# Splitting the global-context sum and GELU at the end of the focal convolution into an early part and a late part

A Trainium2 kernel in raw Bass, reviewed for correctness before it was run.

## The reference

~~~python
import numpy as np
import jax
import jax.numpy as jnp
def _softmax(x, axis=-1):
    return jax.nn.softmax(x, axis=axis)
def _gelu(x):
    return jax.nn.gelu(x, approximate=True)
def _silu(x):
    return jax.nn.silu(x)
def _sigmoid(x):
    return jax.nn.sigmoid(x)
def _layernorm(x, axis=-1, eps=1e-05):
    m = jnp.mean(x, axis=axis, keepdims=True)
    v = jnp.var(x, axis=axis, keepdims=True)
    return (x - m) / jnp.sqrt(v + eps)
def _scatter_add(tgt, idx, src, axis=0):
    return tgt.at[idx].add(src)
def _segment_sum(src, seg, n):
    return jax.ops.segment_sum(src, seg, n)
kernel_name = 'mk_conv_preact_d4_conv_nhwc128_r2_4ae4ec'
def setup_inputs(seed: int=0):
    np.random.seed(seed)
    _w = jnp.asarray
    def _rec_inputs():
        import jax
        import jax.numpy as jnp
        _gk = jax.random.key(seed)
        x = -0.000125 + 0.9999 * jax.random.normal(jax.random.fold_in(_gk, 1), (32, 32, 32, 64), jnp.float32)
        return x
    x = _rec_inputs()
    def _L0_conv_setup():
        import jax, jax.numpy as jnp
        import numpy as np
        BN_EPS = 1e-05
        key = jax.random.key(seed)
        k1, k2, k3 = jax.random.split(key, 3)
        B, IN, NEST, P2, OUT = (32, 32, 32, 64, 32)
        ini = float(np.sqrt(3.0 / OUT / IN))
        A = jax.random.normal(k1, (B, IN, NEST, P2), dtype=jnp.float32)
        P1 = jax.random.uniform(k2, (NEST, OUT, IN), dtype=jnp.float32, minval=-ini, maxval=ini)
        P3 = jax.random.uniform(k3, (NEST, OUT, IN), dtype=jnp.float32, minval=-ini, maxval=ini)
        gamma = jnp.ones((OUT,), dtype=jnp.float32)
        beta = jnp.zeros((OUT,), dtype=jnp.float32)
        return {'A': A, 'P1': P1, 'P3': P3, 'gamma': gamma, 'beta': beta, 'permutation_size1': NEST, 'permutation_size2': P2, 'BATCH_SIZE': B}
    _L0_conv_all = _L0_conv_setup()
    _L0_conv_in = {k: v for k, v in _L0_conv_all.items() if k in ('P1', 'P3', 'gamma', 'beta')}
    del _L0_conv_all
    def _L1_conv_setup():
        import jax, jax.numpy as jnp
        import numpy as np
        H = 64
        def dense(x, W, b):
            return jax.nn.silu(x @ W + b)
        def mlp2(x, Ws, bs):
            h = dense(x, Ws[0], bs[0])
            return dense(h, Ws[1], bs[1])
        def residual(x, Ws, bs):
            return x + mlp2(x, Ws, bs)
        key = jax.random.key(seed)
        ks = jax.random.split(key, 7)
        B, N = (4, 128)
        scale = 1.0 / np.sqrt(H)
        kemb = jax.random.normal(ks[0], (B, N, N, H), dtype=jnp.float32)
        emb_W = jax.random.normal(ks[1], (3, 2, H, H), dtype=jnp.float32) * scale
        emb_b = jnp.zeros((3, 2, H), dtype=jnp.float32)
        mult_W = jax.random.normal(ks[2], (2, 2, H, H), dtype=jnp.float32) * scale
        mult_b = jnp.zeros((2, 2, H), dtype=jnp.float32)
        out_W = jax.random.normal(ks[3], (2, H, H), dtype=jnp.float32) * scale
        out_b = jnp.zeros((2, H), dtype=jnp.float32)
        return {'kemb': kemb, 'emb_W': emb_W, 'emb_b': emb_b, 'mult_W': mult_W, 'mult_b': mult_b, 'out_W': out_W, 'out_b': out_b}
    _L1_conv_all = _L1_conv_setup()
    _L1_conv_in = {k: v for k, v in _L1_conv_all.items() if k in ('emb_W', 'emb_b', 'mult_W', 'mult_b', 'out_W', 'out_b')}
    del _L1_conv_all
    def _L2_conv_setup():
        import jax
        import jax.numpy as jnp
        import numpy as np
        from jax import lax
        B, L, A, C = (32, 64, 32, 64)
        KT = 3
        key = jax.random.key(seed)
        k1, k2, k3 = jax.random.split(key, 3)
        x = jax.random.normal(k1, (B, L, A, C), dtype=jnp.float32)
        W = jax.random.normal(k2, (C, C, KT, 1), dtype=jnp.float32) * (1.0 / np.sqrt(C * KT))
        b = jax.random.normal(k3, (C,), dtype=jnp.float32) * 0.01
        return {'x': x, 'W': W, 'b': b}
    _L2_conv_all = _L2_conv_setup()
    _L2_conv_in = {k: v for k, v in _L2_conv_all.items() if k in ('W', 'b')}
    del _L2_conv_all
    def _L3_conv_setup():
        import jax, jax.numpy as jnp
        import numpy as np
        B, H, W, C = (16, 48, 48, 64)
        FOCAL_LEVEL = 3
        FOCAL_WINDOW = 3
        FOCAL_FACTOR = 2
        LN_EPS = 0.001
        def dwconv_same(x, k):
            return jax.lax.conv_general_dilated(x, k, window_strides=(1, 1), padding='SAME', dimension_numbers=('NHWC', 'HWIO', 'NHWC'), feature_group_count=x.shape[-1])
        key = jax.random.key(seed)
        ks = jax.random.split(key, 12)
        s = 0.02
        out_f = 2 * C + (FOCAL_LEVEL + 1)
        inp = {'x': jax.random.normal(ks[0], (B, H, W, C), dtype=jnp.float32), 'Wf': jax.random.normal(ks[1], (C, out_f), dtype=jnp.float32) * s, 'bf': jnp.zeros((out_f,), dtype=jnp.float32), 'Wh': jax.random.normal(ks[2], (C, C), dtype=jnp.float32) * s, 'bh': jnp.zeros((C,), dtype=jnp.float32), 'gamma': jnp.ones((C,), dtype=jnp.float32), 'beta': jnp.zeros((C,), dtype=jnp.float32), 'Wp': jax.random.normal(ks[3], (C, C), dtype=jnp.float32) * s, 'bp': jnp.zeros((C,), dtype=jnp.float32)}
        for l in range(FOCAL_LEVEL):
            kk = FOCAL_FACTOR * l + FOCAL_WINDOW
            inp[f'k{l}'] = jax.random.normal(ks[4 + l], (kk, kk, 1, C), dtype=jnp.float32) * s
        return inp
    _L3_conv_all = _L3_conv_setup()
    _L3_conv_in = {k: v for k, v in _L3_conv_all.items() if k in ('Wf', 'bf', 'k0', 'k1', 'k2', 'Wh', 'bh', 'gamma', 'beta', 'Wp', 'bp')}
    del _L3_conv_all
    return {'x': x, 'L0_conv_P1': _L0_conv_in['P1'], 'L0_conv_P3': _L0_conv_in['P3'], 'L0_conv_gamma': _L0_conv_in['gamma'], 'L0_conv_beta': _L0_conv_in['beta'], 'L1_conv_emb_W': _L1_conv_in['emb_W'], 'L1_conv_emb_b': _L1_conv_in['emb_b'], 'L1_conv_mult_W': _L1_conv_in['mult_W'], 'L1_conv_mult_b': _L1_conv_in['mult_b'], 'L1_conv_out_W': _L1_conv_in['out_W'], 'L1_conv_out_b': _L1_conv_in['out_b'], 'L2_conv_W': _L2_conv_in['W'], 'L2_conv_b': _L2_conv_in['b'], 'L3_conv_Wf': _L3_conv_in['Wf'], 'L3_conv_bf': _L3_conv_in['bf'], 'L3_conv_k0': _L3_conv_in['k0'], 'L3_conv_k1': _L3_conv_in['k1'], 'L3_conv_k2': _L3_conv_in['k2'], 'L3_conv_Wh': _L3_conv_in['Wh'], 'L3_conv_bh': _L3_conv_in['bh'], 'L3_conv_gamma': _L3_conv_in['gamma'], 'L3_conv_beta': _L3_conv_in['beta'], 'L3_conv_Wp': _L3_conv_in['Wp'], 'L3_conv_bp': _L3_conv_in['bp']}
def reference(x, L0_conv_P1, L0_conv_P3, L0_conv_gamma, L0_conv_beta, L1_conv_emb_W, L1_conv_emb_b, L1_conv_mult_W, L1_conv_mult_b, L1_conv_out_W, L1_conv_out_b, L2_conv_W, L2_conv_b, L3_conv_Wf, L3_conv_bf, L3_conv_k0, L3_conv_k1, L3_conv_k2, L3_conv_Wh, L3_conv_bh, L3_conv_gamma, L3_conv_beta, L3_conv_Wp, L3_conv_bp):
    import jax
    import jax.numpy as jnp
    def _L0_conv_ref(A, P1, P3, gamma, beta, permutation_size1, permutation_size2, BATCH_SIZE):
        import jax, jax.numpy as jnp
        import numpy as np
        BN_EPS = 1e-05
        A1 = jnp.einsum('noi,bint->bont', P1, A)
        A3 = jnp.einsum('noi,bin->bon', P3, A.mean(-1))
        x = A1 + 0.1 * A3[..., None]
        x = jax.nn.relu(x)
        mean = x.mean(axis=(0, 2, 3), keepdims=True)
        var = x.var(axis=(0, 2, 3), keepdims=True)
        xn = (x - mean) * jax.lax.rsqrt(var + BN_EPS)
        return xn * gamma[None, :, None, None] + beta[None, :, None, None]
    def _L1_conv_ref(kemb, emb_W, emb_b, mult_W, mult_b, out_W, out_b):
        import jax, jax.numpy as jnp
        import numpy as np
        H = 64
        def dense(x, W, b):
            return jax.nn.silu(x @ W + b)
        def mlp2(x, Ws, bs):
            h = dense(x, Ws[0], bs[0])
            return dense(h, Ws[1], bs[1])
        def residual(x, Ws, bs):
            return x + mlp2(x, Ws, bs)
        self_message = mlp2(kemb, emb_W[0], emb_b[0])
        kemb_0 = mlp2(kemb, emb_W[1], emb_b[1])
        kemb_1 = mlp2(kemb, emb_W[2], emb_b[2])
        kemb_multed = jnp.einsum('bikh,bkjh->bijh', kemb_0, kemb_1)
        kemb_multed = residual(kemb_multed, mult_W[0], mult_b[0])
        kemb_multed = residual(kemb_multed, mult_W[1], mult_b[1])
        return residual(self_message * kemb_multed, out_W, out_b)
    def _L2_conv_ref(x, W, b):
        import jax
        import jax.numpy as jnp
        import numpy as np
        from jax import lax
        B, L, A, C = (32, 64, 32, 64)
        KT = 3
        length, n_agents = (x.shape[1], x.shape[2])
        xc = jnp.transpose(x, (0, 3, 1, 2))
        res = xc
        pad_t = (KT - 1) // 2
        y = lax.conv_general_dilated(xc, W, window_strides=(1, 1), padding=[(pad_t, pad_t), (0, 0)], dimension_numbers=('NCHW', 'OIHW', 'NCHW')) + b[None, :, None, None]
        agent_sum = jnp.sum(y, axis=3, keepdims=True)
        time_sum = jnp.sum(y, axis=2, keepdims=True)
        scale = (length + n_agents - 2) ** 0.5
        g = (agent_sum + time_sum - y) / scale
        out = jax.nn.relu(g + res)
        return jnp.transpose(out, (0, 2, 3, 1))
    def _L3_conv_ref(x, Wf, bf, k0, k1, k2, Wh, bh, gamma, beta, Wp, bp):
        import jax, jax.numpy as jnp
        import numpy as np
        B, H, W, C = (16, 48, 48, 64)
        FOCAL_LEVEL = 3
        FOCAL_WINDOW = 3
        FOCAL_FACTOR = 2
        LN_EPS = 0.001
        def dwconv_same(x, k):
            return jax.lax.conv_general_dilated(x, k, window_strides=(1, 1), padding='SAME', dimension_numbers=('NHWC', 'HWIO', 'NHWC'), feature_group_count=x.shape[-1])
        gelu = lambda t: jax.nn.gelu(t, approximate=False)
        y = jnp.einsum('bhwc,cd->bhwd', x, Wf) + bf
        q = y[..., :C]
        ctx = y[..., C:2 * C]
        gates = y[..., 2 * C:]
        ctx_all = jnp.zeros_like(ctx)
        for l, k in enumerate((k0, k1, k2)):
            ctx = gelu(dwconv_same(ctx, k))
            ctx_all = ctx_all + ctx * gates[..., l:l + 1]
        ctx_global = gelu(jnp.mean(ctx, axis=(1, 2), keepdims=True))
        ctx_all = ctx_all + ctx_global * gates[..., FOCAL_LEVEL:]
        modulator = jnp.einsum('bhwc,cd->bhwd', ctx_all, Wh) + bh
        x_out = q * modulator
        mu = jnp.mean(x_out, axis=-1, keepdims=True)
        var = jnp.mean(jnp.square(x_out - mu), axis=-1, keepdims=True)
        x_out = (x_out - mu) * jax.lax.rsqrt(var + LN_EPS) * gamma + beta
        x_out = jnp.einsum('bhwc,cd->bhwd', x_out, Wp) + bp
        return x_out
    def _gn(v, G=32, eps=1e-05):
        B_, H_, W_, C_ = v.shape
        g = v.reshape(B_, H_, W_, G, C_ // G)
        m = jnp.mean(g, axis=(1, 2, 4), keepdims=True)
        s = jnp.var(g, axis=(1, 2, 4), keepdims=True)
        return ((g - m) / jnp.sqrt(s + eps)).reshape(v.shape)
    def _ln_c(v, eps=1e-06):
        m = jnp.mean(v, axis=-1, keepdims=True)
        s = jnp.var(v, axis=-1, keepdims=True)
        return (v - m) / jnp.sqrt(s + eps)
    def _ln_t(v, eps=1e-05):
        m = jnp.mean(v, axis=-1, keepdims=True)
        s = jnp.var(v, axis=-1, keepdims=True)
        return (v - m) / jnp.sqrt(s + eps)
    def _to_tokens(v):
        B_, H_, W_, C_ = v.shape
        return v.reshape(B_, H_ * W_, C_)
    def _from_tokens(t, like):
        return t.reshape(like.shape)
    x = x + _L0_conv_ref(_gn(x), L0_conv_P1, L0_conv_P3, L0_conv_gamma, L0_conv_beta, 32, 64, 32)
    x = x + _L1_conv_ref(_gn(x), L1_conv_emb_W, L1_conv_emb_b, L1_conv_mult_W, L1_conv_mult_b, L1_conv_out_W, L1_conv_out_b)
    x = x + _L2_conv_ref(_gn(x), L2_conv_W, L2_conv_b)
    x = x + _L3_conv_ref(_gn(x), L3_conv_Wf, L3_conv_bf, L3_conv_k0, L3_conv_k1, L3_conv_k2, L3_conv_Wh, L3_conv_bh, L3_conv_gamma, L3_conv_beta, L3_conv_Wp, L3_conv_bp)
    return x
_drawn_inputs = setup_inputs
def setup_inputs(seed=0):
    import zlib
    import numpy as np
    out = dict(_drawn_inputs(seed))
    spreads = {'L0_conv_gamma': (1.0, 0.2),
     'L0_conv_beta': (0.0, 0.1),
     'L1_conv_emb_b': (0.0, 0.1),
     'L1_conv_mult_b': (0.0, 0.314),
     'L1_conv_out_b': (0.0, 0.1),
     'L3_conv_bf': (0.0, 0.406),
     'L3_conv_bh': (0.0, 0.1),
     'L3_conv_gamma': (1.0, 0.6),
     'L3_conv_beta': (0.0, 0.8),
     'L3_conv_bp': (0.0, 0.1)}
    factors = {'L0_conv_P3': 4.898,
     'L3_conv_k0': 8.0,
     'L3_conv_k1': 8.0,
     'L3_conv_k2': 64.0,
     'L3_conv_Wh': 8.0}
    for name, (base, spread) in spreads.items():
        noise = np.random.default_rng([zlib.crc32(name.encode()), seed]).standard_normal(out[name].shape)
        drawn = base * np.exp(spread * noise) if base else spread * noise
        out[name] = jnp.asarray(drawn.astype(out[name].dtype))
    for name, factor in factors.items():
        out[name] = (out[name] * factor).astype(out[name].dtype)
    return out
~~~

## The kernel before

This version passed the check below.

Parts that the change does not touch are left out, as marked.

~~~python
from contextlib import ExitStack
import concourse.bass as bass
from concourse import mybir
P = 128
F32 = mybir.dt.float32
BF16 = mybir.dt.bfloat16
ALU = mybir.AluOpType
ACT = mybir.ActivationFunctionType
AX = mybir.AxisListType
B, H, W, C = 32, 32, 32, 64
BH = 2
NS = B // BH
TOK = H * W
W4 = P // H
WB = W // W4
HALF = 512
EPS_GN = 1e-5
EPS_BN = 1e-5
EPS_LN = 1e-3
XCH = 4
NCH = B // XCH
GS = 4
NG = NS // GS
NORM3 = (*(range(GS * g, GS * (g + 1)) for g in range(NG - 1)), range(NS - GS, NS - 1), range(NS - 1, NS))
NORM1 = (range(0, 1), range(1, GS), *(range(GS * g, GS * (g + 1)) for g in range(1, NG)))
COLS = WB * B
LEVELS = 3
KERNELS = (3, 5, 7)
UCH = 8
RING = 2
NU = C // UCH
UH = 2 * H - 1
NP = 3 * W4 // 2
PAIR = 2 * UCH
RUN = H * PAIR
BAND = NP * UH * PAIR
FIRST = (1, 1, 0)
NRUN = (3, 3, NP)
TABLE = tuple(n * UH * PAIR for n in NRUN)
TABLE_AT = (0, TABLE[0], TABLE[0] + TABLE[1])
SLOT = NP * RUN
QP = 32
SUB = UCH * COLS // 1024
NSTEP = LEVELS * NU
NHS = 2 * NS
PROJ_EARLY = 4
PROJ_BEFORE = 8
STAGES = 5
PEELED = 6
def copies(l, w):
    r = KERNELS[l] // 2
    for first in range(2):
        j = w + W4 - r + first
        at, count = j // 2 - FIRST[l], r + 1 - first
        if l < 2 and at + count > 3:
            if at < 3:
                yield at, j % 2, first, 3 - at
            yield 0, j % 2, first + 2 * (3 - at), 1
        else:
            yield at, j % 2, first, count
ORDER = [(l, r - l) for r in range(NU + LEVELS - 1) for l in (2, 1, 0) if 0 <= r - l < NU]
def conv_steps(step):
    at = {which: n for n, which in enumerate(ORDER)}
    for n, (l, cu) in enumerate(ORDER):
        step(l, cu, n, 16 * (n // 2 + 1), n % 2, at.get((l - 1, cu)), at.get((l, cu - 1)))
TICK = (("k2", 1), ("m1b", 3), ("m0a", 2), ("s2", 1), ("t", 5), ("l1", 0), ("m0b", 2), ("k1", 0), ("y", 5), ("co",
        4), ("oa", 3), ("s1", 0), ("l2", 0), ("ob", 3), ("ein", 1), ("m1a", 2))
TICKS = NS + 5
GROUP3 = 9
PROJ_TICK = 17
# ... lines 71 to 99 left out
TURN = {job: n for n, job in enumerate(psum_jobs())}
# ... lines 101 to 120 left out
def conv_preact_kernel(nc, x, P1, P3, bn_gamma, bn_beta, emb_W, emb_b, mult_W, mult_b, out_W, out_b,
                       cW, cb, Wf, bf, k0, k1, k2, Wh, bh_, ln_gamma, ln_beta, Wp, bp, out):
    band_dram = nc.dram_tensor("band_tables", (LEVELS, NU, W4, BAND), F32, kind="Internal")
    rows_dram = nc.dram_tensor("band_rows", (LEVELS, NU, P, SLOT), F32, kind="Internal")
    ctx = ExitStack()
    with ctx:
        def sb(name, shape, dt=F32):
            return ctx.enter_context(nc.sbuf_tensor(name, shape, dt))
        named = {}
        def sem(name):
            if name not in named:
                named[name] = ctx.enter_context(nc.semaphore(name))
            return named[name]
        XB = sb("XB", [P, NS * TOK])
        WK = sb("WK", [P, 24 * TOK + 2 * W])
        RG = sb("RG", [P, RING, SLOT])
        WT = sb("WT", [P, 19, P])
        WCG = sb("WCG", [P, P + 8])
        ROWB = sb("ROWB", [P, 2 * P + P + 8], BF16)
# ... lines 140 to 144 left out
        BC = sb("BC", [P, 24])
        st = sb("st", [P, GS, 12])
        mv = sb("mv", [P, GS, 2])
        TMP = sb("TMP", [P, HALF])
# ... lines 149 to 164 left out
        ps = ctx.enter_context(nc.psum_tensor("ps", [P, 8, HALF], F32))
        def unit(u):
            return ps[:, 2 * u:2 * u + 2, :].rearrange("p a n -> p (a n)")
        EB, MB, OB, CB, QB, HB, LG, LB, PB, BG, BB, CB63, PB2 = 0, 6, 10, 12, 13, 14, 15, 16, 17, 18, 19, 20, 21
        WE, WM, WO, WC, WQ, WHI, CEN, WPI = 0, 6, 10, 12, 15, 16, 17, 18
        WTAP, WCB = 0, 3
        GFL = gates[:, :, :].rearrange("p l n -> p (l n)")
        XA = XB[:, :].rearrange("p (b k c) -> p b k c", b=B, k=WB)
        AF = WK[:, 0:B * WB * C]
        AV = AF.rearrange("p (s k g c) -> p g s k c", g=BH, s=NS, k=WB)
        def A(b0, n, k=slice(0, WB)):
            return AV[:, b0 // NS, b0 % NS:b0 % NS + n, k, :]
        SQ = [WK[:, 16384 + 2048 * i:18432 + 2048 * i] for i in range(2)]
# ... lines 178 to 184 left out
        RGF = RG[:, :, :].rearrange("p r n -> p (r n)")
        P1N, P3N, P1T, P3T = (RGF[:, 1024 * i:1024 * (i + 1)].rearrange("p (k m) -> p k m", k=WB) for i in range(4))
        CWN = RGF[:, 4096:4096 + 3 * P].rearrange("p (t m) -> p t m", t=3)
        CWR = RGF[:, 4480:4480 + 3 * C]
# ... lines 189 to 191 left out
        ROWF = TMP[:, 0:392]
        ROWR = GFL[:, 0:392]
        meanm = GFL[:, 784:784 + P]
        ROWH = GFL[:, 392:784].bitcast(BF16).rearrange("p (a n) -> p a n", a=2)
        HI = [WK[:, 16384 + TOK * i:16384 + TOK * (i + 1)] for i in range(8)]
        LO = [RGF[:, TOK * i:TOK * (i + 1)] for i in range(6)]
        G, HK, HL, K1T, G3 = LO[0], LO[4], LO[5], HI[0], HI[6]
        HALO = 17 * W
        GT = WK[:, 23 * TOK:23 * TOK + 2 * HALO].rearrange("p (r n) -> p r n", r=BH)
        SPREAD = TMP
# ... lines 202 to 212 left out
        XBS = XB[:, :].rearrange("p (s n) -> p s n", s=NS)
        CTX = WK[:, 0:16384]
        CT = [WK[:, 16384 + 2048 * l:18432 + 2048 * l] for l in range(LEVELS)]
        RSUM = WK[:, 22528:24576]
        GLOB = CT[0]
        def ctxv(b, c=C):
            return b.rearrange("p (g c n) -> p g c n", g=BH, c=c)
        MBT, QT, XO, SQT, XR, OT = ([WK[:, 18432 + 1024 * i + HALF * j:18432 + 1024 * i + HALF * (j + 1)] for j in range(2)]
# ... lines 221 to 228 left out
        def _(sp):
# ... lines 230 to 278 left out
            for l in range(LEVELS):
                for w in range(W4):
                    sp.dma_start(band_dram.ap()[l, :, w, 0:TABLE[l]].rearrange("p (m n) -> p m n", n=378),
                                 zeros.to_broadcast([NU, TABLE[l] // 378, 378])).then_inc(sem("band_zeroed"), 16)
            sp.wait_ge(sem("band_zeroed"), 16 * LEVELS * W4)
            taps = 0
# ... lines 285 to 296 left out
            def spread_bands(l, cu):
                for w in range(W4):
# ... lines 299 to 302 left out
                    dst = bass.AP(tensor=rows_dram.ap().tensor,
                                  offset=((l * NU + cu) * P + P // 2 * half + e) * SLOT,
                                  ap=[[RUN, NRUN[l]], [2 * SLOT, H], [1, RUN]])
                    sp.dma_start(dst, src).then_inc(sem("band_spread"), 16)
            for l, cu in ORDER:
                spread_bands(l, cu)
            sp.wait_ge(sem("pj1_mm"), NS - GS)
            sp.wait_ge(sem("band_spread"), 16 * NSTEP * W4)
            def load_bands(l, cu, n):
                slot = n % RING
                if n >= RING:
                    sp.wait_ge(sem("conv_mm"), SUB * n - SUB * (RING - 1))
                sp.dma_start(RG[:, slot, 0:RUN * NRUN[l]], rows_dram.ap()[l, cu, :, 0:RUN * NRUN[l]]
                             ).then_inc(sem(f"ring_loaded{slot}"), 16)
            for n, (l, cu) in enumerate(ORDER):
                load_bands(l, cu, n)
            def store(item):
                if item(4):
                    s, hh, low = item(4)
                    sp.wait_ge(sem("ot_ready"), 2 * s + hh + 1)
                    for bh in range(BH):
                        dst = out.rearrange("(g s) h (a q t) c -> g s a h q (t c)", g=BH, a=2, q=W4)
                        sp.dma_start(dst[bh, bass.ds(s, 1), hh, :, :, :].rearrange("o h q n -> (o h) q n"),
                                     OT[hh][:, 256 * bh:256 * (bh + 1)]).then_inc(sem(f"stored{hh}"), 16)
            half_slots(sp, store)
            for j in range(2):
                sp.wait_ge(sem(f"stored{j}"), NS * 16 * BH)
        @block.gpsimd
        def _(pool):
            nc.gpsimd.memset(RGF[:, 0:2048], 0.0).then_inc(sem("p_zeroed"), 1)
            nc.gpsimd.memset(ident[:, :], 0.0).then_inc(sem("ident_zero"), 1)
            pool.wait_ge(sem("ident_zero"), 1)
            nc.gpsimd.affine_select(out=ident[:, :], in_=ident[:, :], compare_op=ALU.not_equal, fill=1.0, base=0,
                                    pattern=[[-1, P]], channel_multiplier=1).then_inc(sem("ident_set"), 1)
# ... lines 337 to 340 left out
            nc.gpsimd.memset(CWN, 0.0).then_inc(sem("zeroed"), 1)
            pool.wait_ge(sem("mhalf_set"), 1)
            pool.wait_ge(sem("rowb_set"), 1)
            for q in range(2):
                e = SPREAD[C * q:C * q + H, :].rearrange("p (h w) -> p h w", w=W)
                one = ident[C * q:C * q + H, 80 * q:80 * q + 16].rearrange("p (h o) -> p h o", o=1)
                nc.gpsimd.tensor_copy(e, one.to_broadcast([H, 16, W])).then_inc(sem("spread_set"), 1)
                p = slice(C * q + H, C * (q + 1))
                e = SPREAD[p, :].rearrange("p (h w) -> p h w", w=W)
                one = ident[p, p].rearrange("p (o w) -> p o w", o=1)
                nc.gpsimd.tensor_copy(e, one.to_broadcast([W, 16, W])).then_inc(sem("spread_set"), 1)
                pool.wait_ge(sem("spread_set"), 2 * q + 2)
            pool.wait_ge(sem("bnvar_ready"), 1)
            nc.gpsimd.tensor_tensor(small[:, 4:5], small[:, 3:4], mhalf[:, 0:1], ALU.pow).then_inc(sem("bnrstd"), 1)
            def norm1_pow(g):
                pool.wait_ge(sem("gnvar1"), g + 1)
                c = slice(NORM1[g].start, NORM1[g].stop)
                nc.gpsimd.tensor_tensor(gm1[:, 3, c], gm1[:, 2, c], mhalf[:, c], ALU.pow).then_inc(sem("gnrstd1"), 1)
            def norm2_pow(s):
                pool.wait_ge(sem("gnvar2"), s + 1)
                f = gm2[:, s % GS, :]
                nc.gpsimd.tensor_tensor(f[:, 3:4], f[:, 2:3], mhalf[:, 0:1], ALU.pow).then_inc(sem("gnrstd2"), 1)
                pool.wait_ge(sem("gnrstd2"), s + 1)
                nc.gpsimd.tensor_tensor(f[:, 1:2], f[:, 0:1], f[:, 3:4], ALU.mult).then_inc(sem("norm2_ready"), 1)
            def norm3_pow(g):
                pool.wait_ge(sem("gnvar4"), g + 1)
                c = slice(NORM3[g].start, NORM3[g].stop)
                nc.gpsimd.tensor_tensor(gm4[:, 3, c], gm4[:, 2, c], mhalf[:, c], ALU.pow).then_inc(sem("gnrstd4"), 1)
            def residual2(s):
                pool.wait_ge(*out_of("ob", s))
                nc.gpsimd.tensor_tensor(M(s), M(s), HT(s), ALU.add).then_inc(sem("res2"), 1)
            def add_x2(s):
                pool.wait_ge(sem("res2"), s + 1)
                nc.gpsimd.tensor_tensor(XBS[:, s, :], XBS[:, s, :], M(s), ALU.add).then_inc(sem("x2_ready"), 1)
            norm1_pow(0)
            norm1_pow(1)
            for t in range(TICKS + 1):
                tick(t, (add_x2, 4), (norm2_pow, 4), (residual2, 3))
                if t % GS == GS - 2 and t < NS - GS:
                    norm1_pow(t // GS + 2)
                if t >= GROUP3 and (t - GROUP3) % GS == 0 and t < GROUP3 + GS * (NG - 1):
                    norm3_pow((t - GROUP3) // GS)
            norm3_pow(NG - 1)
            norm3_pow(NG)
            pool.wait_ge(sem("gated"), NSTEP)
            pool.wait_ge(sem("glob_out"), 2)
            gl = GLOB.rearrange("p (g c s) -> p g c s", g=BH, c=C)
            gt = gates[:, 3, :].rearrange("p (g k s) -> p k g s", g=BH, k=WB)
            al = CTX.rearrange("p (g c k s) -> p k g c s", g=BH, c=C, k=WB)
            def global_context(item):
                if item(0):
                    s, hh, low = item(0)
                    t = TG[hh].rearrange("p (k g c) -> p k g c", k=4, g=BH)
                    one = bass.ds(s, 1)
                    g_b = gl[:, :, :, one].rearrange("p g c o -> p o g c").to_broadcast([P, 4, BH, C])
                    t_b = gt[:, 4 * hh:4 * hh + 4, :, one].to_broadcast([P, 4, BH, C])
                    nc.gpsimd.tensor_tensor(t, g_b, t_b, ALU.mult).then_inc(sem("tg_ready"), 1)
                    pool.wait_ge(sem("tg_ready"), 2 * s + hh + 1)
                    if low >= 2:
                        pool.wait_ge(sem("mb_mm"), 2 * s + hh - 1)
                    nc.gpsimd.tensor_tensor(AS[hh].rearrange("p (k g c) -> p k g c", k=4, g=BH), t,
                                            al[:, 4 * hh:4 * hh + 4, :, :, one].rearrange("p k g c o -> p k g (c o)"),
                                            ALU.add).then_inc(sem("as_ready"), 1)
                    pool.wait_ge(sem("as_ready"), 2 * s + hh + 1)
            half_slots(pool, global_context)
        @block.scalar
        def _(act):
            act.wait_ge(sem("ones_set"), 2)
            nc.scalar.activation(small[:, 31:32], ones[:, 0:1], ACT.Sqrt).then_inc(sem("sqrt_there"), 1)
            def squares(ch):
                act.wait_ge(sem(f"x_loaded{ch}"), 16 * W4)
# ... lines 412 to 426 left out
            def relu(ch):
                for u in range(2):
                    n = 2 * ch + u
                    act.wait_ge(sem("relu_mm"), n + 1)
                    r0 = A(XCH * ch, XCH, slice(4 * u, 4 * (u + 1))).rearrange("p b k c -> p k b c")
                    o = unit(2 + u).rearrange("p (k b c) -> p k b c", k=4, b=XCH)
                    nc.scalar.activation(r0, o, ACT.Relu, accum_out=xs[:, 0, n:n + 1]).then_inc(sem("relu_done"), 1)
                for u in range(2):
                    n = 2 * ch + u
                    act.wait_ge(sem("relu_done"), n + 1)
                    if n > 0:
                        act.wait_ge(sem("relu_sq"), n)
                    r0 = A(XCH * ch, XCH, slice(4 * u, 4 * (u + 1))).rearrange("p b k c -> p k b c")
                    nc.scalar.activation(JUNK.rearrange("p (k b c) -> p k b c", k=4, b=XCH), r0, ACT.Square,
                                         accum_out=xs[:, 1, n:n + 1]).then_inc(sem("relu_sq"), 1)
# ... lines 442 to 444 left out
            act.wait_ge(sem("pt_mm"), 1)
            nc.scalar.activation(P1T.rearrange("p k m -> p (k m)"), unit(2), ACT.Copy).then_inc(sem("pt_ready"), 1)
            nc.scalar.activation(P3T.rearrange("p k m -> p (k m)"), unit(3), ACT.Copy, scale=0.1 / C
                                 ).then_inc(sem("pt_ready"), 1)
            squares(1)
# ... lines 450 to 459 left out
            def batch_norm(slots):
                for i in slots:
                    v = AF[:, 1024 * i:1024 * (i + 1)]
                    nc.scalar.activation(v, v, ACT.Identity, bias=small[:, 6:7], scale=small[:, 5:6]
                                         ).then_inc(sem("bn_applied"), 1)
            def to_channels(s):
                act.wait_ge(sem("xt_mm"), s + 1)
                act.wait_ge(sem("x1_ready"), min(2 * s + 2, NS))
                nc.scalar.activation(XBS[:, s, :].rearrange("p (h a k) -> p k a h", h=H, a=W4),
                                     unit(pair("xt", s)).rearrange("p (k a h) -> p k a h", k=WB, a=W4),
                                     ACT.Copy).then_inc(out_of("xt", s)[0], 1)
            def silu(job, s, dst, bias):
# ... lines 472 to 508 left out
            def norm2(s):
                f = gm2[:, s % GS, :]
                act.wait_ge(sem("norm2_ready"), s + 1)
                if s >= 1:
                    act.wait_ge(sem("sums_ready"), s)
                    act.wait_ge(sem("xh_ready"), 4 * s)
                    act.wait_ge(sem("half_turned"), 16 * 4 * s)
                nc.scalar.activation(G3, XBS[:, s, :], ACT.Identity, bias=f[:, 1:2], scale=f[:, 3:4]
                                     ).then_inc(sem("g2_ready"), 1)
            def flip(s):
# ... lines 519 to 521 left out
                for q in range(2):
                    for r in range(BH):
                        at = q * (HALF - W)
                        act.dma_start(GT[C * q:C * (q + 1), r, :], G3[C * r:C * (r + 1), at:at + HALO]
                                      ).then_inc(sem("half_turned"), 16)
# ... lines 527 to 531 left out
            def project_out(s):
                act.wait_ge(sem("pj0_mm"), s + 1)
                src = unit(pair("pj0", s)).rearrange("p (k m) -> p k m", k=4)
                for bh in range(BH):
                    nc.scalar.activation(
                        CTX.rearrange("p (g c k s) -> p g k c s", g=BH, c=C, k=WB)[:, bh, 0:4, :, s],
                        src[:, :, C * bh:C * (bh + 1)], ACT.Copy)
                nc.scalar.activation(
                    gates[:, :, :].rearrange("p l (g k s) -> p k g l s", k=WB, g=BH)[:, 0:4, :, :, s],
# ... lines 541 to 545 left out
            for t in range(TICKS):
                tick(t, (self2, 1), (times, 5), (right1, 0), (m0b, 2), (left1, 0), (oa, 3), (self1, 0), (norm2, 4),
                     (ob, 3), (right2, 0), (flip, 4), (m1a, 2))
                u = t
                for i in arriving(u):
                    if i != 2:
                        to_channels(i)
                if u == 0:
                    batch_norm(range(NS // 2, NS))
                for i in projected(u):
                    project_out(i)
                tick(t, (left2, 0), (m1b, 2), (m0a, 1))
            for i in range(NS - GS, NS):
                project_out(i)
            def gelu(l, cu, n, loads, odd, ready, prev):
                for j in range(SUB):
                    act.wait_ge(sem("conv_mm"), SUB * n + j + 1)
                    if prev is not None and j == 0:
                        act.wait_ge(sem("gated"), prev + 1)
                    c = UCH // SUB
                    nc.scalar.activation(ctxv(CT[l], UCH)[:, :, c * j:c * (j + 1), :].rearrange("p g c n -> p c g n"),
                                         unit(2 * odd + j).rearrange("p (c g n) -> p c g n", c=c, g=BH), ACT.Gelu
                                         ).then_inc(sem("conv_out"), 1)
            conv_steps(gelu)
            act.wait_ge(sem("glob_mm"), 1)
            act.wait_ge(sem("gated"), NSTEP)
            for j in range(2):
                nc.scalar.activation(GLOB[:, 1024 * j:1024 * (j + 1)], unit(j), ACT.Gelu, scale=1.0 / TOK
                                     ).then_inc(sem("glob_out"), 1)
            def tail(item):
                if item(2):
                    s, hh, low = item(2)
                    act.wait_ge(sem("q_mm"), 2 * s + hh + 1)
                    if low >= 2:
                        act.wait_ge(sem("xo_ready"), 2 * s + hh - 1)
                    nc.scalar.activation(QT[hh], ps[:, 1, :], ACT.Identity, bias=BC[:, QB:QB + 1]).then_inc(sem("q_ready"), 1)
                if item(1):
                    s, hh, low = item(1)
                    act.wait_ge(sem("mb_mm"), 2 * s + hh + 1)
                    if low >= 2:
                        act.wait_ge(sem("mod_mm"), 2 * s + hh - 1)
                    nc.scalar.activation(MBT[hh].rearrange("p (h n e) -> p n h e", h=H, e=2),
                                         ps[:, 0, :].rearrange("p (n h e) -> p n h e", h=H, e=2),
                                         ACT.Copy).then_inc(sem("mb_ready"), 1)
                if item(3):
                    s, hh, low = item(3)
                    if low >= 2:
                        act.wait_ge(sem("xres_mm"), 2 * s + hh - 1)
                    xg = XBS[:, bass.ds(s, 1), :].rearrange("p o (h a w) -> p (o h) a w", h=H, a=2)[:, :, hh, :]
                    nc.scalar.activation(XR[hh].rearrange("p (h w) -> p h w", h=H), xg, ACT.Identity,
                                         bias=BC[:, PB2:PB2 + 1]).then_inc(sem("xr_ready"), 1)
                    act.wait_ge(sem("xcy_mm"), 2 * s + hh + 1)
                    if low >= 1:
# ... lines 599 to 602 left out
                    if low >= 2:
                        act.wait_ge(sem("rs_ready"), 2 * s + hh - 1)
                    nc.scalar.activation(sd[:, hh, :], vr[:, :], ACT.Sqrt, bias=BC[:, 22:23], scale=1.0 / C
                                         ).then_inc(sem("sd_ready"), 1)
            half_slots(act, tail)
        @block.vector
        def _(dve):
# ... lines 610 to 616 left out
            TS, TT, STT = nc.vector.tensor_scalar, nc.vector.tensor_tensor, nc.vector.scalar_tensor_tensor
            cp = nc.vector.tensor_copy
            nc.vector.memset(ones[:, :], 1.0).then_inc(sem("ones_set"), 1)
            nc.vector.memset(onesb[:, :], 1.0).then_inc(sem("ones_set"), 1)
            nc.vector.memset(BC[:, 22:23], EPS_LN).then_inc(sem("eps_set"), 1)
            nc.vector.memset(epsm[:, 0:1], 0.0).then_inc(sem("epsm_set"), 1)
            nc.vector.memset(epsm[:, 1:2], EPS_GN / P).then_inc(sem("epsm_set"), 1)
            nc.vector.memset(SHARE, 1.0 / (32 * 2 * TOK)).then_inc(sem("ones_set"), 1)
            nc.vector.memset(sums[:, :, :, :], 0.0).then_inc(sem("sums_zero"), 1)
            link(nc.vector.memset(PLUS, 0.0))
# ... lines 627 to 716 left out
            TS(WT[:, WC:WC + 3, :].rearrange("p t m -> p (t m)"), ps[:, 0, 0:3 * P], 1.0 / scale, None, ALU.mult
               ).then_inc(sem("bc_ready"), 1)
            TS(BC[:, CB63:CB63 + 1], BC[:, CB:CB + 1], (H + W - 1) / scale, None, ALU.mult).then_inc(sem("bc_ready"), 1)
            dve.wait_ge(sem("bc_ready"), 2)
            for r in range(BH):
# ... lines 722 to 751 left out
            def to_channels(s):
                dve.wait_ge(sem("xt_mm"), s + 1)
                dve.wait_ge(sem("x1_ready"), min(2 * s + 2, NS))
                cp(XBS[:, s, :].rearrange("p (h a k) -> p k a h", h=H, a=W4),
                   unit(pair("xt", s)).rearrange("p (k a h) -> p k a h", k=WB, a=W4)).then_inc(out_of("xt", s)[0], 1)
            def slot_stats(to, s, done):
                for j in range(2):
                    nc.vector.bn_stats(to[:, s % GS, 6 * j:6 * j + 6], XBS[:, s, HALF * j:HALF * (j + 1)]
                                       ).then_inc(sem(done), 1)
            def group_stats(slots, stats, done, to, ready):
                dve.wait_ge(sem(done), 2 * slots.stop)
                for j in slots:
                    ins = nc.vector.bn_aggr(mv[:, j % GS, :], stats[:, j % GS, :])
# ... lines 765 to 789 left out
            def norm1(s):
                dve.wait_ge(sem("gnrstd1"), 1 + [s in g for g in NORM1].index(True))
                if s >= 1:
                    dve.wait_ge(sem("s1_mm"), s)
# ... lines 794 to 870 left out
            def norm3(s):
                dve.wait_ge(sem("gnrstd4"), 1 + [s in g for g in NORM3].index(True))
                if s < 3 or s == NS - GS:
                    dve.wait_ge(sem("k_turned"), NS)
# ... lines 875 to 884 left out
            def project_out(s):
                dve.wait_ge(sem("pj1_mm"), s + 1)
                src = unit(pair("pj1", s)).rearrange("p (k m) -> p k m", k=4)
                for bh in range(BH):
                    cp(CTX.rearrange("p (g c k s) -> p g k c s", g=BH, c=C, k=WB)[:, bh, 4:8, :, s],
                       src[:, :, C * bh:C * (bh + 1)])
                cp(gates[:, :, :].rearrange("p l (g k s) -> p k g l s", k=WB, g=BH)[:, 4:8, :, :, s],
                   src[:, :, P:P + 8].rearrange("p k (g l) -> p k g l", g=BH)).then_inc(out_of("pj1", s)[0], 1)
# ... lines 893 to 934 left out
            def gate_and_add(l, cu, n, loads, odd, ready, prev):
                dve.wait_ge(sem("conv_out"), SUB * n + SUB)
                if n > 0:
                    dve.wait_ge(sem("gated"), n)
                v = ctxv(CT[l], UCH)
                a = CTX.rearrange("p (g u c n) -> p u g c n", g=BH, u=NU, c=UCH)[:, bass.ds(cu, 1)
                                                                                  ].rearrange("p o g c n -> p (o g) c n")
                gate = gates[:, l, :].rearrange("p (g o n) -> p g o n", g=BH, o=1)
                if l == 0:
                    TT(a, v, gate.to_broadcast([P, BH, UCH, COLS // BH]), ALU.mult).then_inc(sem("gated"), 1)
                elif l == 1:
                    for g in range(BH):
                        for j in range(2):
                            c = slice(4 * j, 4 * (j + 1))
                            t = TMP[:, :].rearrange("p (c n) -> p c n", c=4)
                            piece = 2 * g + j
                            if piece > 0:
                                dve.wait_ge(sem("tmp_added"), 3 * cu + piece)
                            TT(t, v[:, g, c, :], gate[:, g].to_broadcast([P, 4, COLS // BH]), ALU.mult
                               ).then_inc(sem("tmp_ready"), 1)
                            dve.wait_ge(sem("tmp_ready"), 4 * cu + (piece + 1))
                            TT(a[:, g, c, :], a[:, g, c, :], t, ALU.add
                               ).then_inc(sem("tmp_added" if piece < 3 else "gated"), 1)
                else:
                    for g in range(BH):
                        r = RSUM.rearrange("p (g u c s) -> p g u c s", g=BH, u=NU, c=UCH)[:, g, bass.ds(cu, 1)]
                        nc.vector.tensor_reduce(r.rearrange("p o c s -> p (o c) s"),
                                                v[:, g].rearrange("p c (k s) -> p c s k", s=NS), AX.X, ALU.add
                                                ).then_inc(sem("rsum_ready"), 1)
                    dve.wait_ge(sem("rsum_ready"), BH * cu + BH)
                    TT(v, v, gate.to_broadcast([P, BH, UCH, COLS // BH]), ALU.mult).then_inc(sem("ct2_gated"), 1)
                    dve.wait_ge(sem("ct2_gated"), cu + 1)
                    TT(a, a, v, ALU.add).then_inc(sem("gated"), 1)
            conv_steps(gate_and_add)
            dve.wait_ge(sem("glob_out"), 2)
            def tail(item):
                if item(2):
                    s, hh, low = item(2)
                    dve.wait_ge(sem("q_ready"), 2 * s + hh + 1)
                    dve.wait_ge(sem("mod_mm"), 2 * s + hh + 1)
                    if low >= 2:
                        dve.wait_ge(sem("xcy_mm"), 2 * s + hh - 1)
                    STT(out=XO[hh], in0=ps[:, 2, :], scalar=BC[:, HB:HB + 1], in1=QT[hh],
                        op0=ALU.add, op1=ALU.mult).then_inc(sem("xo_ready"), 1)
                if item(4):
                    s, hh, low = item(4)
                    dve.wait_ge(sem("sd_ready"), 2 * s + hh + 1)
                    nc.vector.reciprocal(rs[:, hh, :], sd[:, hh, :]).then_inc(sem("rs_ready"), 1)
                    dve.wait_ge(sem("rs_ready"), 2 * s + hh + 1)
                    if low >= 2:
                        dve.wait_ge(sem(f"stored{hh}"), s * (16 * BH))
                    ot = OT[hh].rearrange("p (g t c) -> p t g c", g=BH, t=4)
                    r = rs[:, hh, :].rearrange("p (t g o) -> p t g o", t=4, g=BH).to_broadcast([P, 4, BH, C])
                    TT(ot, xcy(hh)[:, :, 1, :].rearrange("p t (g c) -> p t g c", g=BH), r, ALU.mult
                       ).then_inc(sem("scaled"), 1)
                    dve.wait_ge(sem("scaled"), 2 * s + hh + 1)
                    dve.wait_ge(sem("xres_mm"), 2 * s + hh + 1)
                    TT(ot, ot, ps[:, 3, :].rearrange("p (t g c) -> p t g c", t=4, g=BH), ALU.add
                       ).then_inc(sem("ot_ready"), 1)
# ... lines 994 to 1010 left out
        def _(pe):
# ... lines 1012 to 1028 left out
            def means0(ch):
                pe.wait_ge(sem("pairs_ready"), ch + 1)
                mm(ps[:, 2 + ch % 2, 0:256], ones[:, :], PAIRS[ch % 2]).then_inc(sem("mean0_mm"), 1)
            def layer0(ch, u):
                pe.wait_ge(sem("a_ready"), ch + 1)
# ... lines 1034 to 1176 left out
            def co(s):
                pe.wait_ge(sem("stats2_ready"), s + 1)
                u = open_pair("co", s)
                mm(ps[:, 2 * u, 0:2], pairm[:, :], mv2[:, s % GS, :], True, False)
                mm(ps[:, 2 * u, 0:2], ones[:, :], epsm[:, :], False, True).then_inc(sem("co_mm"), 1)
            def times(s):
                pe.wait_ge(sem("xh_ready"), 4 * s + 4)
# ... lines 1184 to 1207 left out
            def spread(s):
# ... lines 1209 to 1213 left out
                for q in range(2):
                    p = slice(C * q, C * (q + 1))
                    last = mm(ps[:, 2 * pair("y", s) + q, :], tb[p, s % 2, :], SPREAD[p, :], False, True)
                last.then_inc(sem("y_mm"), 1)
            def project(s):
                g4 = G4(s).rearrange("p (k n) -> p k n", k=WB)
                for half, job in enumerate(("pj0", "pj1")):
                    pe.wait_ge(sem("g4_ready"), s + 1)
                    u = open_pair(job, s)
# ... lines 1223 to 1255 left out
            def conv(l, cu, n, loads, odd, ready, prev):
                slot = odd
                v = ctxv(CTX if l == 0 else CT[l - 1], C if l == 0 else UCH)
                if l >= 1:
                    pe.wait_ge(sem("conv_out"), SUB * ready + SUB)
                pe.wait_ge(sem(f"ring_loaded{slot}"), loads)
                def band(p, j0, j1, c):
                    return RG[p, slot, RUN * j0:RUN * j1].rearrange("p (m c) -> p m c", c=UCH)[:, :, c]
                every = slice(0, P)
                lo, hi = slice(0, P // 2), slice(P // 2, P)
                def out(c):
                    return ps[:, 4 * slot + c // 2, COLS * (c % 2):COLS * (c % 2 + 1)].rearrange("p (g n) -> p g n", g=BH)
                def inp(c):
                    if l == 0:
                        return v[:, :, UCH * cu + c, :]
                    return v[:, :, c, :]
                def free(j):
                    if n >= 2:
                        pe.wait_ge(sem("conv_out"), SUB * n + (j - 3))
                if l == 2:
                    for j in range(SUB):
                        free(j)
                        for c in range(UCH // SUB * j, UCH // SUB * (j + 1)):
                            o, x = out(c), inp(c)
                            mm(o, band(every, 2, 4, c), x, True, False)
                            mm(o[:, :, 0:NS * (WB - 1)], band(every, 0, 2, c), x[:, :, NS:], False, False)
                            last = mm(o[:, :, NS:], band(every, 4, 6, c), x[:, :, 0:NS * (WB - 1)], False, True)
                        last.then_inc(sem("conv_mm"), 1)
                    return
                for j in range(SUB):
                    free(j)
                    for c in range(UCH // SUB * j, UCH // SUB * (j + 1)):
                        mm(out(c), band(every, 1, 3, c), inp(c), c % 2 == 0, False)
                for j in range(SUB):
                    for c in range(UCH // SUB * j, UCH // SUB * (j + 1)):
                        o, x = out(c), inp(c)
                        mm(o[hi, :, 0:NS * (WB - 1)], band(lo, 0, 1, c), x[lo, :, NS:], False, c % 2 == 1)
                        last = mm(o[lo, :, NS:], band(hi, 0, 1, c), x[hi, :, 0:NS * (WB - 1)], False, c % 2 == 1)
                    last.then_inc(sem("conv_mm"), 1)
            conv_steps(conv)
            pe.wait_ge(sem("rsum_ready"), BH * NU)
            for j in range(4):
                last = mm(ps[:, j, :], ones[:, :], RSUM[:, HALF * j:HALF * (j + 1)])
            last.then_inc(sem("glob_mm"), 1)
            pe.wait_ge(sem("glob_out"), 2)
            def tail(item):
                if item(2):
                    s, hh, low = item(2)
                    pe.wait_ge(sem("g4b_ready"), 2 * s + hh + 1)
                    if low >= 1:
                        pe.wait_ge(sem("q_ready"), 2 * s + hh)
                    mm(ps[:, 1, :], WT[:, WQ, :], G4B[hh]).then_inc(sem("q_mm"), 1)
                    pe.wait_ge(sem("mb_ready"), 2 * s + hh + 1)
                    if low >= 1:
                        pe.wait_ge(sem("xo_ready"), 2 * s + hh)
                    mm(ps[:, 2, :], WT[:, WHI, :], MBT[hh]).then_inc(sem("mod_mm"), 1)
                if item(4):
                    s, hh, low = item(4)
                    pe.wait_ge(sem("xr_ready"), 2 * s + hh + 1)
                    if low >= 1:
                        pe.wait_ge(sem("ot_ready"), 2 * s + hh)
                    y = XR[hh].rearrange("p (n t) -> p t n", t=4)
                    for t in range(4):
                        last = nc.tensor.transpose(ps[:, 3, P * t:P * (t + 1)], y[:, t, :], ident[:, :])
                    last.then_inc(sem("xres_mm"), 1)
                if item(1):
                    s, hh, low = item(1)
                    pe.wait_ge(sem("as_ready"), 2 * s + hh + 1)
                    if low >= 1:
# ... lines 1325 to 1338 left out
_INS = ['x', 'L0_conv_P1', 'L0_conv_P3', 'L0_conv_gamma', 'L0_conv_beta', 'L1_conv_emb_W', 'L1_conv_emb_b',
# ... lines 1340 to 1342 left out
_OUTS = [((32, 32, 32, 64), 'float32')]
def kernel(**inputs):
# ... lines 1345 to 1350 left out
    for name in _INS:
        a = _np.ascontiguousarray(inputs[name])
        arrays[f"in_{name}_dram"] = a
        args.append(nc.dram_tensor(f"in_{name}_dram", a.shape, _mybir.dt.from_np(a.dtype), kind="ExternalInput").ap())
    for i, (shape, dtype) in enumerate(_OUTS):
        dt = _mybir.dt.from_np(_np.dtype(dtype))
        args.append(nc.dram_tensor(f"out_{i}_dram", shape, dt, kind="ExternalOutput").ap())
# ... lines 1358 to 1361 left out
~~~

## The change

The global context averages the last convolution level over all tokens with a ones-matmul over `RSUM`, then applies GELU into `GLOB`. Until now this whole step waited for the last channel group. The new version sums and activates the first 56 channels (`LATE` = 896 columns per batch half) as soon as seven of the eight groups are reduced. Only the last 128 columns per half are left for after the final reduction. This takes matmul and activation time off the serial stretch between the convolution pipeline and the tail.

~~~diff
--- before.py
+++ after.py
@@ -42,8 +42,9 @@
 QP = 32
 SUB = UCH * COLS // 1024
 NSTEP = LEVELS * NU
 NHS = 2 * NS
+LATE = (C - UCH) * NS
 PROJ_EARLY = 4
 PROJ_BEFORE = 8
 STAGES = 5
 PEELED = 6
@@ -382,9 +383,9 @@
                     norm3_pow((t - GROUP3) // GS)
             norm3_pow(NG - 1)
             norm3_pow(NG)
             pool.wait_ge(sem("gated"), NSTEP)
-            pool.wait_ge(sem("glob_out"), 2)
+            pool.wait_ge(sem("glob_out"), 2 * BH)
             gl = GLOB.rearrange("p (g c s) -> p g c s", g=BH, c=C)
             gt = gates[:, 3, :].rearrange("p (g k s) -> p k g s", g=BH, k=WB)
             al = CTX.rearrange("p (g c k s) -> p k g c s", g=BH, c=C, k=WB)
             def global_context(item):
@@ -566,13 +567,14 @@
                     nc.scalar.activation(ctxv(CT[l], UCH)[:, :, c * j:c * (j + 1), :].rearrange("p g c n -> p c g n"),
                                          unit(2 * odd + j).rearrange("p (c g n) -> p c g n", c=c, g=BH), ACT.Gelu
                                          ).then_inc(sem("conv_out"), 1)
             conv_steps(gelu)
-            act.wait_ge(sem("glob_mm"), 1)
-            act.wait_ge(sem("gated"), NSTEP)
-            for j in range(2):
-                nc.scalar.activation(GLOB[:, 1024 * j:1024 * (j + 1)], unit(j), ACT.Gelu, scale=1.0 / TOK
-                                     ).then_inc(sem("glob_out"), 1)
+            act.wait_ge(sem("gated"), ORDER.index((0, NU - 1)) + 1)
+            for n, c in enumerate((slice(0, LATE), slice(LATE, 1024))):
+                act.wait_ge(sem("glob_mm"), n + 1)
+                for bh in range(BH):
+                    nc.scalar.activation(GLOB[:, 1024 * bh:1024 * (bh + 1)][:, c], unit(bh)[:, c], ACT.Gelu, scale=1.0 / TOK
+                                         ).then_inc(sem("glob_out"), 1)
             def tail(item):
                 if item(2):
                     s, hh, low = item(2)
                     act.wait_ge(sem("q_mm"), 2 * s + hh + 1)
@@ -965,9 +967,9 @@
                     TT(v, v, gate.to_broadcast([P, BH, UCH, COLS // BH]), ALU.mult).then_inc(sem("ct2_gated"), 1)
                     dve.wait_ge(sem("ct2_gated"), cu + 1)
                     TT(a, a, v, ALU.add).then_inc(sem("gated"), 1)
             conv_steps(gate_and_add)
-            dve.wait_ge(sem("glob_out"), 2)
+            dve.wait_ge(sem("glob_out"), 2 * BH)
             def tail(item):
                 if item(2):
                     s, hh, low = item(2)
                     dve.wait_ge(sem("q_ready"), 2 * s + hh + 1)
@@ -1292,13 +1294,15 @@
                         mm(o[hi, :, 0:NS * (WB - 1)], band(lo, 0, 1, c), x[lo, :, NS:], False, c % 2 == 1)
                         last = mm(o[lo, :, NS:], band(hi, 0, 1, c), x[hi, :, 0:NS * (WB - 1)], False, c % 2 == 1)
                     last.then_inc(sem("conv_mm"), 1)
             conv_steps(conv)
-            pe.wait_ge(sem("rsum_ready"), BH * NU)
-            for j in range(4):
-                last = mm(ps[:, j, :], ones[:, :], RSUM[:, HALF * j:HALF * (j + 1)])
-            last.then_inc(sem("glob_mm"), 1)
-            pe.wait_ge(sem("glob_out"), 2)
+            for done, parts in ((NU - 1, ((0, 512), (512, LATE))), (NU, ((LATE, 1024),))):
+                pe.wait_ge(sem("rsum_ready"), BH * done)
+                for bh in range(BH):
+                    for a, b in parts:
+                        last = mm(unit(bh)[:, a:b], ones[:, :], RSUM[:, 1024 * bh + a:1024 * bh + b])
+                last.then_inc(sem("glob_mm"), 1)
+            pe.wait_ge(sem("glob_out"), 2 * BH)
             def tail(item):
                 if item(2):
                     s, hh, low = item(2)
                     pe.wait_ge(sem("g4b_ready"), 2 * s + hh + 1)
~~~

## The check

The check is the build for the chip, then a run in the instruction-level simulator with its race detector on. The run must end, and the outputs must be finite and agree with the reference within bounds. The ways it can end:

A. it passes
B. a data race: two accesses to the same memory (SBUF, PSUM or DRAM) that nothing orders, a PSUM bank conflict among them
C. a semaphore race: a wait that different increments can meet, or an increment or clear that is not ordered with a wait and can change what the wait sees
D. deadlock or hang: instructions wait on each other for ever, whether the build finds the cycle, the simulator stops, or the run times out
E. NaN or inf turns up in an output or on the way
F. wrong values: finite, but they differ from the reference by more than the check allows
G. a read of memory that was never written or still holds another tile's data, or an access out of bounds
H. the build refuses the kernel: no space, an operand or instruction that the hardware rules do not allow, or a check of the builder such as low-precision accumulation
I. the chip stops the program with an error

## The review, before the run

Numbers used: `SUB` = 2, `NU` = 8, `NSTEP` = 24, `LATE` = 896. `ORDER` ends with n = 20 (0,7), n = 21 (2,6), n = 22 (1,7), n = 23 (2,7). Even n uses banks 0–3 and odd n uses banks 4–7. `unit(0)` is banks 0–1 and `unit(1)` is banks 2–3.

**First matmul group against the last GELU of banks 0–3.** The group now waits only for `rsum_ready` >= 14, which comes from n = 21. The last user of banks 0–3 is n = 22, which ACT reads. PE has already run conv n = 23, whose `pe.wait_ge(sem("conv_out"), SUB * ready + SUB)` with ready = 22 demands 46. Both GELU halves of n = 22 are therefore done. GELU n = 23 reads banks 4–7. Safe.

**`RSUM` columns.** The layout is (g u c s), so group 7 occupies columns 896–1023 of each half. `rsum_ready` 14 covers columns 0–895 and 16 covers the rest. Safe.

**`GLOB` over `CT[0]`.** DVE last reads `CT[0]` at n = 20, and ACT waits for `gated` >= 21. PE last reads it in conv n = 22, and ACT's GELU n = 22 waited for that `conv_mm`. Safe.

**ACT no longer waits for `gated` 24.** The tail buffers overlay `CT[1]`, `CT[2]` and `RSUM`. ACT's first tail write follows `mb_mm`, which follows `as_ready`, and Pool issues that after `gated` >= `NSTEP`. `XR` over `RSUM` also follows `glob_mm` >= 2. Safe.

**Counts.** `glob_mm` goes 1, 2 and the waits are 1, 2. `glob_out` gets four increments, and PE, DVE and Pool all wait for 4. There is no cycle: the second matmul group needs only DVE, which needs only `conv_out` 48.

**Written-bits.** The late matmul opens a group in a bank that already holds finished columns. `first_mm` clears bits and not data, and level 2 of `conv` already packs two such groups in a bank. Values survive.

**Second matmul group against ACT's first two reads.** This place deserves the least trust. A bank holds 512 fp32 columns, and 896 is not a bank boundary. The early part of `unit(0)` is bank 0 plus columns 0–383 of bank 1; for `unit(1)` it is bank 2 plus columns 0–383 of bank 3. The late part, `(LATE, 1024)`, is columns 384–511 of banks 1 and 3, on the same 128 partitions.

ACT reads `unit(bh)[:, c]` with `c = slice(0, LATE)` after `glob_mm` >= 1. PE writes the late columns after `pe.wait_ge(sem("rsum_ready"), BH * done)` with done = 8. That wait leads back to DVE's reduction of (2,7), then to `conv_out` 48, then to ACT's GELU n = 23. This GELU precedes the `GLOB` activations in ACT's program. PE waits for no `glob_out` until after both groups, and ACT's early reads do not wait for `glob_mm` 2. Nothing orders the two in either direction.

The columns are disjoint, but the Trainium skill's page "PSUM — Partial Sum Buffer" says a TensorE write and a ScalarE read in one bank and quadrant collide even at different addresses. The old code had one `glob_mm` and all reads after it, so this could not arise. Elsewhere in the code shown, reuse is ordered per bank: `free(j)` and the tail waits do this.

The times are also close. After `conv_out` 48, DVE spends about 2.3 us on two 1024-element reductions. ACT's two 896-column reads take roughly 0.9 us each, starting once PE's four early matmuls finish. Overlap on bank 1 or bank 3 is likely. A detector that works from ordering reports the pair whatever the timing.

A cut at column 512 would separate the parts by bank. A PE wait for `glob_out` >= 2 before the second group would order them.

**Shapes.** Widths 512, 384 and 128 each stay inside one bank. Dtypes are unchanged.

Chances: A 13%, B 80%, C 2%, D 1%, E 0.5%, F 1.5%, G 1%, H 0.5%, I 0.5%.

Forecast: B.

## The result

The version failed with a data race.

~~~text
PsumBankConflict: PSUM bank conflict (core 0): PE WRITE(ps) and the earlier Activation READ(ps) both use PSUM bank 1, partitions 0-31, and nothing orders them: the earlier instruction is Activation instruction #483 and engine PE is only synchronized with Activation instructions through #482. Two engines may not access one 2048-byte PSUM bank within the same 32-partition quadrant at the same time, reads included and whether or not their bytes overlap (here partitions 0-127 on Activation and 0-127 on PE): the bank is one single-ported RAM per partition and the hardware does not arbitrate. On trn2 the NEFF runs to completion and NRT reports TRAINIUM_NC_ERROR_TYPE_PSUM_COLLISION (NRT_EXEC_COMPLETED_WITH_ERR, code 1004), a colliding read can return corrupted data and a colliding Activation or DVE write is mostly dropped; measured for every pairing of a PE write, an Activation read or write and a DVE read or write in one block, clean across quadrants and across banks. Order the two with a semaphore wait, or put them on different banks. (neuron-cc's scheduler fences such pairs, in a pass concourse does not run; Tile serializes the accesses to each PSUM bank.)
Prior Instruction I-1778 : ACT Activation wait:S[glob_mm]>=1 out=[dt.float32@WK_set+16384:[[24640, 128], [1, 896]]] in=[dt.float32@ps_set:[[4096, 128], [1, 896]], 0, 0.0009765625, 0] func=ActivationFunctionType.Gelu  update:S[glob_out]++1
Current Instruction I-9149 :  PE Matmult wait:S[rsum_ready]>=16 out=[dt.float32@ps_set+896:[[4096, 128], [1, 128]]] in=[dt.float32@WK_set+23424:[[24640, 128], [1, 128]], dt.float32@ones_set:[[128, 128], [1, 128]]] start_tensor_calc=True stop_tensor_calc=True tile_size=(128, 128) tile_position=(0, 0) 
~~~

## The repair

A later version passed the same check. Against the failing version:

~~~diff
--- before.py
+++ after.py
@@ -566,19 +566,19 @@
                     c = UCH // SUB
                     nc.scalar.activation(ctxv(CT[l], UCH)[:, :, c * j:c * (j + 1), :].rearrange("p g c n -> p c g n"),
                                          unit(2 * odd + j).rearrange("p (c g n) -> p c g n", c=c, g=BH), ACT.Gelu
                                          ).then_inc(sem("conv_out"), 1)
             conv_steps(gelu)
             act.wait_ge(sem("gated"), ORDER.index((0, NU - 1)) + 1)
             for n, c in enumerate((slice(0, LATE), slice(LATE, 1024))):
                 act.wait_ge(sem("glob_mm"), n + 1)
                 for bh in range(BH):
-                    nc.scalar.activation(GLOB[:, 1024 * bh:1024 * (bh + 1)][:, c], unit(bh)[:, c], ACT.Gelu, scale=1.0 / TOK
+                    nc.scalar.activation(GLOB[:, 1024 * bh:1024 * (bh + 1)][:, c], unit(2 * n + bh)[:, c], ACT.Gelu, scale=1.0 / TOK
                                          ).then_inc(sem("glob_out"), 1)
             def tail(item):
                 if item(2):
                     s, hh, low = item(2)
                     act.wait_ge(sem("q_mm"), 2 * s + hh + 1)
                     if low >= 2:
                         act.wait_ge(sem("xo_ready"), 2 * s + hh - 1)
                     nc.scalar.activation(QT[hh], ps[:, 1, :], ACT.Identity, bias=BC[:, QB:QB + 1]).then_inc(sem("q_ready"), 1)
                 if item(1):
@@ -1289,23 +1289,23 @@
                     for c in range(UCH // SUB * j, UCH // SUB * (j + 1)):
                         mm(out(c), band(every, 1, 3, c), inp(c), c % 2 == 0, False)
                 for j in range(SUB):
                     for c in range(UCH // SUB * j, UCH // SUB * (j + 1)):
                         o, x = out(c), inp(c)
                         mm(o[hi, :, 0:NS * (WB - 1)], band(lo, 0, 1, c), x[lo, :, NS:], False, c % 2 == 1)
                         last = mm(o[lo, :, NS:], band(hi, 0, 1, c), x[hi, :, 0:NS * (WB - 1)], False, c % 2 == 1)
                     last.then_inc(sem("conv_mm"), 1)
             conv_steps(conv)
-            for done, parts in ((NU - 1, ((0, 512), (512, LATE))), (NU, ((LATE, 1024),))):
-                pe.wait_ge(sem("rsum_ready"), BH * done)
+            for n, parts in enumerate((((0, 512), (512, LATE)), ((LATE, 1024),))):
+                pe.wait_ge(sem("rsum_ready"), BH * (NU - 1 + n))
                 for bh in range(BH):
                     for a, b in parts:
-                        last = mm(unit(bh)[:, a:b], ones[:, :], RSUM[:, 1024 * bh + a:1024 * bh + b])
+                        last = mm(unit(2 * n + bh)[:, a:b], ones[:, :], RSUM[:, 1024 * bh + a:1024 * bh + b])
                 last.then_inc(sem("glob_mm"), 1)
             pe.wait_ge(sem("glob_out"), 2 * BH)
             def tail(item):
                 if item(2):
                     s, hh, low = item(2)
                     pe.wait_ge(sem("g4b_ready"), 2 * s + hh + 1)
                     if low >= 1:
                         pe.wait_ge(sem("q_ready"), 2 * s + hh)
                     mm(ps[:, 1, :], WT[:, WQ, :], G4B[hh]).then_inc(sem("q_mm"), 1)
~~~

## Which parts matter

Each of these was run through the same check:

- only the part of the repair at lines 575 to 575 (from `nc.scalar.activation(GLOB[:, 1024 * bh:1024 * (bh + 1)][:, c], unit(bh`) of the failing version: failed with a data race, as before
- only the part of the repair at lines 1298 to 1302 (from `for done, parts in ((NU - 1, ((0, 512), (512, LATE))), (NU, ((LATE, 10`) of the failing version: passed the check

## Why

**The fault.** `LATE` is (64 − 8) × 16 = 896. A bank of `ps` holds 512 fp32 columns, so column 896 of `unit(bh)` lies inside that unit's second bank, at bank column 384.

PE's first group writes `((0, 512), (512, LATE))`. This fills bank 0 and columns 0–383 of bank 1, then bank 2 and columns 0–383 of bank 3. The second group writes `((LATE, 1024),)`, which is columns 384–511 of the same banks 1 and 3.

ACT reads `unit(bh)[:, c]` with `slice(0, LATE)` after `act.wait_ge(sem("glob_mm"), n + 1)` with n = 0. PE goes from its first group straight to `pe.wait_ge(sem("rsum_ready"), BH * done)` with done = 8, that is 16, and waits for `glob_out` only after both groups.

The `rsum_ready` wait does reach ACT indirectly. The value 16 needs DVE's reduction of (2,7), n = 23, which waits for `conv_out` 48, the last GELU of the pipeline. That GELU comes before the `GLOB` activations in ACT's program, so PE knows nothing of those reads.

**The message.** It agrees operand by operand.
- The earlier instruction waits `glob_mm`>=1, has 896 columns at `ps` offset 0 and writes `WK_set+16384`, the start of `GLOB`. It is the trip n = 0, bh = 0.
- The later one waits `rsum_ready`>=16, writes 128 columns at `ps_set+896` and reads `WK_set+23424`, which is `RSUM` (22528) plus 896. It is the second group's matmul for bh = 0.
- Column 896 is bank 1, as reported. PE is synchronised only through #482, and the read is #483. That fits the chain ending at the last convolution GELU.

By the code, bh = 1 has the same unordered pair on bank 3. The message shows only the first pair.

**The repair.** On PE, `mm(unit(2 * n + bh)[:, a:b], ...)` sends the second group to `unit(2)` and `unit(3)`, so it writes banks 5 and 7. ACT's early reads stay in banks 0–3. The last earlier user of banks 4–7 is GELU n = 23, which `rsum_ready` 16 already orders. The conflict is removed, not hidden. The PE part alone passed, so these lines decide the race. Rewriting the wait as `BH * (NU - 1 + n)` gives the same 14 and 16.

The ACT line, `unit(2 * n + bh)[:, c]`, has no part in removing the race. Alone it failed as before, because PE still wrote banks 1 and 3. It is needed for the values, however.

With the PE part alone, ACT's second trip still reads columns 896–1023 of `unit(0)` and `unit(1)`, where no sum was written. By the code these hold pre-GELU outputs of the convolution at n = 22, channels 3 and 7 of its group, second batch half. Scaled by 1/`TOK`, they go into `GLOB` for the last eight channels.

That variant passed, so the check's bounds did not notice wrong context values there. Its pass shows the race gone, not the result right. The complete repair moves both ends together.

**Not settled.** How large the error of the PE-only variant is, and whether the two accesses overlap in time. Two other cures follow from the code and were not run: splitting at column 512, or making PE wait for `glob_out` >= 2 before its second group.

## On a chip

It can do harm on a chip when the accesses coincide. The Trainium skill's page "PSUM — Partial Sum Buffer" says a TensorE write and a ScalarE read in one bank and quadrant are not arbitrated, raise `PSUM_COLLISION` (status 1004) and can spoil the read even at disjoint columns, and the tool message says the same. Whether they coincide in a given execution depends on timing, which nothing shown measures.

## The review in hindsight

The forecast and the pair of instructions were right. The deciding step was to turn 896 into banks ("896 is not a bank boundary") and then follow `rsum_ready` 16 back to `conv_out` 48. That showed the chain ends at the GELU of n = 23, one step before the `GLOB` reads, and that no `glob_out` wait stands between PE's two groups.

One sentence claims more than was worked out: "Overlap on bank 1 or bank 3 is likely." The figures given are two ACT reads of about 0.9 us each against about 2.3 us of DVE reductions. If ACT started right after `conv_out` 48, its reads would end first. On these figures, overlap needs PE's early matmuls to finish about half a microsecond or more after that point, and their duration was not estimated. The forecast did not depend on it, since the detector works from ordering.

## What to carry to other kernels

When one PSUM handoff is split into an early and a late part, convert the split column into banks of 512 fp32 columns. Disjoint columns of one bank, in the same 32-partition quadrant, still need an order between the engine that reads the first part and PE writing the second. Follow each wait back to the exact instruction that satisfies it, because a chain may stop just before the read that matters. When a result is moved to another bank, move writer and reader together: here a version that moved only the writer passed the check while its code reads columns holding older data.
